# A change to a kernel

A Trainium2 kernel in raw Bass. Each change is traced through the code before it is run; then its result is given, and at the end why.

## The inputs

From the reference program:

~~~python
kernel_name = 'mk_cond_resid_d2_seqx_r8_a7a738'
~~~

The reference program's inputs, by name, type and shape:

~~~text
x: float32 [32, 128, 128]
condB_tauraws: float32 [32]
cond_256: float32 [32, 32]
condB_bn2: float32 [32]
cond_1024: float32 [32, 128]
itok_Sx32_0_1023: int32 [128, 32]
condB_uprev: float32 [32]
mask_SxS_bk0: bool [128, 128]
mask_Sx32_bk1: bool [128, 32]
L0_cond_tau_ctx: float32 []
L0_cond_Wg: float32 [128, 256]
L0_cond_bg: float32 [128]
L0_cond_Wn1: float32 [32, 128]
L0_cond_bn1: float32 [32]
L0_cond_Wsoma: float32 [128, 128]
L0_cond_bsoma: float32 [128]
L0_cond_Wtemp: float32 [128, 128]
L0_cond_btemp: float32 [128]
L0_cond_Wout: float32 [128, 128]
L0_cond_gamma: float32 [128]
L0_cond_beta: float32 [128]
L1_cond_Wq: float32 [128, 128]
L1_cond_bq: float32 [128]
L1_cond_Wk: float32 [128, 128]
L1_cond_bk: float32 [128]
L1_cond_Wv: float32 [128, 128]
L1_cond_bv: float32 [128]
L1_cond_Wo: float32 [128, 128]
L1_cond_bo: float32 [128]
~~~

## The kernel

This version passes the check below. Parts that the changes do not touch are left out, as marked.

~~~python
from contextlib import ExitStack
import numpy as np
import concourse.bass as bass
from concourse import mybir
F32 = mybir.dt.float32
BF16 = mybir.dt.bfloat16
I32 = mybir.dt.int32
U8 = mybir.dt.uint8
ALU = mybir.AluOpType
ACT = mybir.ActivationFunctionType
AX_X = mybir.AxisListType.X
P = 128
B = 32
GB = 4
G = B // GB
W = GB * P
D = 32
Q = 8
NCH = P // Q
NJ = NCH * D // P
H = 16
DH = P // H
K_SPARSE = 32
TERMS_Q = (0, 1, 0, 2, 1, 0)
TERMS_K = (0, 0, 1, 0, 1, 2)
NT = len(TERMS_Q)
KR = NT * DH
SLOT = 64
NU = H // 2
NZ = H // 4
BIG = 1.0e30
NT_RING = 8
SHIFTED_BY_POOL = (1, 2)
MOVED_BY_DVE = (1, 3)
SCALE = float(1.0 / np.sqrt(np.float32(DH)))
WCOLS = ["wg_x", "wg_ctx", "wsoma", "wtemp", "wout", "wq", "wk", "wv", "wo"]
COLS = ["bg", "bsoma", "btemp", "bq", "bk", "bmod", "bn1", "tau4"]
C_WN1 = len(COLS)
C_BLEND = C_WN1 + D
C_COLS = C_BLEND + D
R_TAU = 4 * P
R_U = R_TAU + D + 1
R_END = R_U + B
C_LT, C_LTM = 0, P
C_A = 2 * P
C_AM = C_A + NCH * D
C_P = C_AM + NCH * D
C_PM = C_P + D
C_T = C_PM + D
C_K = C_T + Q
C_END = C_K + P
VEC_STEPS = ["neg_abs_tau", "neg_relu_tau", "gate_biases", "mod_bias", "q_bias", "k_bias", "ones0", "ones1",
# ... lines 53 to 57 left out
ACT_STEPS = ["exp_tau", "softplus", "lt", "exp_blend", "decay_p", "apow", "decay_a", "exp_u", "w_a", "w_b3"]
def vec(name):
    return VEC_STEPS.index(name) + 1
def scal(name):
    return ACT_STEPS.index(name) + 1
def build(nc, x, w, wn2, cols, rows, consts, ident_in, idx, masks, out):
    with ExitStack() as ctx:
        def sb(name, shape, dt=F32):
            return ctx.enter_context(nc.sbuf_tensor(name, shape, dt))
        def sem(name):
            return ctx.enter_context(nc.semaphore(name))
        ident_sb = sb("ident_sb", [P, P])
        ident = ident_sb[:]
        w_sb = sb("w_sb", [P, len(WCOLS), P])
        wt = {n: w_sb[:, k, :] for k, n in enumerate(WCOLS)}
        wn2_sb = sb("wn2_sb", [D + 1, P])
        cols_sb = sb("cols_sb", [P, C_COLS])
# ... lines 75 to 101 left out
        x1b_all = sb("x1b_all", [P, B, P])
# ... lines 103 to 112 left out
        ARENA = 20 * W * 2 + 4 * W
        arena = sb("arena", [P, ARENA])
        at = [0]
        def take(n):
            at[0] += n
            assert at[0] <= ARENA, at[0]
            return arena[:, at[0] - n:at[0]]
# ... lines 120 to 152 left out
        oT = [take(W) for _ in range(2)]
        vx = [take(H * D).rearrange("p (h e) -> p h e", h=H) for _ in range(2)]
        nbias = [take(P) for _ in range(2)]
        dtmp = take(P)
        attn = [take(P) for _ in range(2)]
        attnT = [take(P) for _ in range(2)]
        yout = [take(W).rearrange("p (b c) -> p b c", b=GB) for _ in range(2)]
# ... lines 160 to 172 left out
        ps = [ctx.enter_context(nc.psum_tensor(f"ps{u}", [P, 4, W], F32)) for u in range(2)]
        def bank(u, k):
            return ps[u][:, k, :]
        names = (
            "small_loaded const_loaded x_loaded0 x_loaded1 w_loaded idx_loaded vec_step act_step blend_turned "
# ... lines 178 to 183 left out
            "a_done stack_loaded0 stack_loaded1 logits_begun score_ps negt_ready shifted prob_ready probT_ps "
            "probT_act probT_dve pv_ps oT_ready on_ps rden_ready attn_ready attnT_ps attnT_ready y_ps y_ready "
            "y_stored0 y_stored1 lncnt_ready neg_lc_ready v_copied bias_a bias_ready vx_zeroed ")
        s = {n: sem(n) for n in names.split()}
        block = ctx.enter_context(nc.Block())
        def at_start(i, m, before):
            return isinstance(i, int) and 2 * i + m < before
        def grp(i, m, k=1, c=0):
            return i * (2 * k) + (m * k + c)
        def group_cols(i, m):
            return bass.ds(i * (2 * W) + m * W, W)
        def group_rows(i, m):
            return bass.ds(i * (2 * GB) + m * GB, GB)
        def by_row(ap):
            return ap.rearrange("p (b c) -> p b c", b=GB)
        def each_row(ap):
            return ap.unsqueeze(1).broadcast_to([P, GB, P])
        def pipeline(eng, front, step, end):
            front(0, 0)
            step(0, 0)
            with eng.Fori(0, G // 2 - 1) as i:
                step(i, 1)
                step(i, 2)
            end()
        x_v = x.rearrange("b t c -> t b c")
        out_v = out.rearrange("b t c -> t b c")
        LAST = G // 2 - 1
        NB2 = 2 * GB
        EXPS = [1 if z in SHIFTED_BY_POOL else 4 for z in range(NZ)]
        def exps_of(i, c):
            return i * (sum(EXPS) * NB2) + (sum(EXPS) * (c // NZ) + sum(EXPS[:c % NZ]))
        def shifts_of(i, c):
            n = len(SHIFTED_BY_POOL)
            return i * (n * NB2) + (n * (c // NZ) + sum(z in SHIFTED_BY_POOL for z in range(c % NZ)))
        def probT_moved(eng, i, c):
            by_dve = c % NZ in MOVED_BY_DVE
            n = len(MOVED_BY_DVE) if by_dve else NZ - len(MOVED_BY_DVE)
            eng.wait_ge(s["probT_dve" if by_dve else "probT_act"],
                        i * (n * NB2) + (n * (c // NZ) + sum((z in MOVED_BY_DVE) == by_dve for z in range(c % NZ + 1))))
        @block.sync
        def _(sp):
            for dst, src, done in ((rows_sb[:], rows.broadcast_to([P, R_END]), "small_loaded"),
                                   (cols_sb[:], cols, "small_loaded"), (ident, ident_in, "small_loaded"),
                                   (by_row(xn[0]), x_v[:, 0:GB, :], "x_loaded0"), (c_sb, consts, "const_loaded"),
                                   (w_sb[:], w, "w_loaded"), (wn2_sb[:], wn2, "w_loaded"),
                                   (by_row(xn[1]), x_v[:, GB:2 * GB, :], "x_loaded1"),
                                   (idx_i[:], idx, "idx_loaded"), (masks_sb[:], masks, "idx_loaded")):
                sp.dma_start(dst, src).then_inc(s[done], 16)
            def load_x(i, m):
                sp.wait_ge(s["ctx_ps"], grp(i, m, 1, -1))
                sp.wait_ge(s["xb_ready"], grp(i, m, 1, -1))
                sp.dma_start(by_row(xn[m % 2]), x_v[:, group_rows(i, m), :]).then_inc(s[f"x_loaded{m % 2}"], 16)
            with sp.Fori(0, G // 2 - 1) as i:
                for m in (2, 3):
                    load_x(i, m)
            def load_stack(i, u):
                for which, (parts, terms) in enumerate(((q_parts, TERMS_Q), (k_parts, TERMS_K))):
                    for n, part in enumerate(terms):
                        for slot in range(2):
                            r0 = slot * SLOT + n * DH
                            dst = stack[u][which][r0:r0 + DH, :, :]
                            src = parts[slot * SLOT:(slot + 1) * SLOT, part, group_cols(i, u)]
                            sp.dma_start(dst, src).then_inc(s[f"stack_loaded{u}"], 16)
            def store(i, u):
                sp.wait_ge(s["y_ready"], i * NB2 + GB * (u + 1))
                sp.dma_start(out_v[:, group_rows(i, u), :], yout[u]).then_inc(s[f"y_stored{u}"], 16)
            sp.wait_ge(s["out_ps"], G - 1)
            load_stack(0, 0)
            sp.wait_ge(s["a_done"], 4)
            load_stack(0, 1)
            with sp.Fori(0, G // 2 - 1) as i:
                for u in range(2):
                    sp.wait_ge(s["score_ps"], i * (NZ * NB2) + NZ * GB * (u + 1))
                    load_stack(i + 1, u)
                    store(i, u)
            for u in range(2):
                store(G // 2 - 1, u)
            sp.wait_ge(s["y_stored0"], 16 * G // 2)
            sp.wait_ge(s["y_stored1"], 16 * G // 2)
        @block.tensor
        def _(pe):
            pe.wait_ge(s["small_loaded"], 48)
            pe.wait_ge(s["vec_step"], vec("blend_4"))
            pe.transpose(bank(1, 0)[:, 0:P], bl_4, ident).then_inc(s["blend_turned"], 1)
            def four(out_bank, lhs, rhs, done):
                for b in range(GB):
                    cs = slice(b * P, b * P + P)
                    mm = pe.matmul(out_bank[:, cs], lhs(cs), rhs(cs), start=True, stop=True)
                mm.then_inc(s[done], 1)
            def turned(out_bank, src, done):
                for b in range(GB):
                    cs = slice(b * P, b * P + P)
                    mm = pe.transpose(out_bank[:, cs], src[:, cs], ident)
                mm.then_inc(s[done], 1)
            def f_inputs(i, m):
                u = m % 2
                pe.wait_ge(s[f"x_loaded{u}"], i * 16 + 16 * (m // 2 + 1))
                if not at_start(i, m, 2):
                    pe.wait_ge(s["temporal_ready"], grp(i, m, 1, -1))
                turned(bank(u, 0), xn[u], "xT_ps")
                if at_start(i, m, 1):
                    pe.wait_ge(s["vec_step"], vec("lt"))
                four(bank(u, 1), lambda cs: xn[u][:, cs], lambda cs: lt[:], "ctx_ps")
            def f_dense(i, m):
                u = m % 2
                if at_start(i, m, 1):
                    pe.wait_ge(s["w_loaded"], 32)
                if not at_start(i, m, 2):
                    pe.wait_ge(s["ln_ready"], grp(i, m, GB, -GB))
                pe.wait_ge(s["xT_ready"], grp(i, m, 1, 1))
                pe.matmul(bank(u, 3)[0:D, :], wn1, xT[u], start=True, stop=True).then_inc(s["h1_ps"], 1)
                pe.matmul(bank(u, 0), wt["wsoma"], xT[u], start=True, stop=True).then_inc(s["soma_ps"], 1)
                pe.matmul(bank(u, 2), wt["wg_x"], xT[u], start=True, stop=False)
                pe.wait_ge(s["ctx_ready"], grp(i, m, 1, 1))
                pe.matmul(bank(u, 2), wt["wg_ctx"], ctxT[u], start=False, stop=True).then_inc(s["wg_ps"], 1)
            def f_modulation(i, m):
                u = m % 2
                pe.wait_ge(s["h1_ready"], grp(i, m, 1, 1))
                pe.matmul(bank(u, 1), wn2_sb[0:D, :], h1T[u][0:D, :], start=True, stop=True).then_inc(s["modT_ps"], 1)
                for b in range(GB):
                    mm = pe.matmul(bank(u, 3)[:, b * D:b * D + D], h1T[u][0:D + 1, b * P:b * P + P],
                                   wn2_sb[:, 0:D], start=True, stop=True)
                mm.then_inc(s["modn_ps"], 1)
            def f_gated(i, m):
                u = m % 2
                pe.wait_ge(s["gated_ready"], grp(i, m, 1, 1))
                turned(bank(u, 2), gT[u], "gn_ps")
# ... lines 311 to 325 left out
            def b_states(i, m):
                u = m % 2
                pe.wait_ge(s["gn_ready"], grp(i, m, 1, 1))
                for j in range(NJ):
# ... lines 330 to 336 left out
                    for b in range(GB):
# ... lines 338 to 340 left out
                        mm = pe.matmul(bank(u, 2 + j % 2)[:, cs], mod_a[u][:, b * W + j * P:b * W + j * P + P],
                                       gn[u][:, cs], start=True, stop=True)
                    mm.then_inc(s["state_ps"], 1)
            def b_cross(i, m):
                u = m % 2
                pe.wait_ge(s["prod_ready"], grp(i, m, Q, Q))
                pe.wait_ge(s["bh_ready"], grp(i, m, NJ, NJ))
                for j in range(NJ):
                    mm = pe.matmul(bank(u, 0)[32 * j:32 * j + 32, :], decay_p[:], bh[u][:, j, :],
                                   start=True, stop=True)
                mm.then_inc(s["cross_ps"], 1)
            def b_crossT(i, m):
                u = m % 2
                pe.wait_ge(s["cross_ready"], grp(i, m, 1, 1))
                turned(bank(u, 1), crn[u], "crossT_ps")
            def b_gate(i, m):
                u = m % 2
                pe.wait_ge(s["temporal_ready"], grp(i, m, 1, 1))
                pe.matmul(bank(u, 2), wt["wtemp"], temporalT[u], start=True, stop=True).then_inc(s["temp_ps"], 1)
            def b_out(i, m):
                u = m % 2
                if at_start(i, m, 1):
                    pe.wait_ge(s["vec_step"], vec("w_out"))
                pe.wait_ge(s["mixed_ready"], grp(i, m, 1, 1))
                four(bank(u, 3), lambda cs: sg[u][:, cs], lambda cs: wt["wout"], "out_ps")
            def c_x1T(i, m):
                u = m % 2
                pe.wait_ge(s["x1_ready"], grp(i, m, 1, 1))
                pe.wait_ge(s["modn_tanh"], (G if isinstance(i, int) and 2 * i + m > G - 3 else grp(i, m, 1, 3)))
                pe.wait_ge(s["ln_ready"], grp(i, m, GB, GB))
                turned(bank(u, 3), x1g[u], "x1T_ps")
            def c_qk(i, m):
                u = m % 2
                pe.wait_ge(s["gn_ready"], (G if isinstance(i, int) and 2 * i + m > G - 3 else grp(i, m, 1, 3)))
                pe.wait_ge(s["temp_tanh"], grp(i, m, 1, 1))
                pe.wait_ge(s["x1T_ready"], grp(i, m, 1, 1))
                pe.matmul(bank(u, 2), wt["wq"], x1T, start=True, stop=True).then_inc(s["q_ps"], 1)
                pe.matmul(bank(u, 3), wt["wk"], x1T, start=True, stop=True).then_inc(s["k_ps"], 1)
            def c_v(i, m):
                u = m % 2
                pe.wait_ge(s["qk_f_ready"], grp(i, m, 2, 1))
                four(bank(u, 2), lambda cs: x1T[:, cs], lambda cs: wt["wv"], "v_ps")
            def front(i, m):
                f_inputs(i, m)
                f_dense(i, m)
                f_modulation(i, m)
                f_gated(i, m)
                f_lags(i, m, range(Q))
            def step(i, m):
                f_inputs(i, m + 1)
                b_states(i, m)
                f_dense(i, m + 1)
                b_cross(i, m)
                f_modulation(i, m + 1)
                b_crossT(i, m)
                f_gated(i, m + 1)
                if not at_start(i, m, 1):
                    c_x1T(i, m - 1)
                f_lags(i, m + 1, range(0, 4))
                b_gate(i, m)
                if not at_start(i, m, 1):
                    c_qk(i, m - 1)
                f_lags(i, m + 1, range(4, 6))
                b_out(i, m)
                if not at_start(i, m, 1):
                    c_v(i, m - 1)
                f_lags(i, m + 1, range(6, Q))
            def end():
                b_states(LAST, 1)
                c_x1T(LAST, 0)
# ... lines 411 to 418 left out
                c_v(LAST, 1)
            pipeline(pe, front, step, end)
            pe.wait_ge(s["v_stored"], G)
            pe.sem_inc(s["a_done"], 1)
            pe.wait_ge(s["a_done"], 4)
            def scores(i, n, z):
                u, b = n // GB % 2, n % GB
                if z == 0 and b == 0:
                    pe.wait_ge(s[f"stack_loaded{u}"], i * (16 * 4 * NT) + 16 * 4 * NT * (1 + n // NB2))
                c = NZ * n + z
                if isinstance(i, int) and NZ * NB2 * i + c < 2:
                    pass
                else:
                    pe.wait_ge(s["negt_ready"], i * (4 * NZ * NB2) + 4 * (c - 1))
                for k in range(4):
                    r0, tile = SLOT * (z % 2), 4 * (z // 2) + k
                    mm = pe.matmul(ps[0][:, c % 2, k * P:k * P + P],
                                   stack[u][0][r0:r0 + KR, tile, b * P:b * P + P],
                                   stack[u][1][r0:r0 + KR, tile, b * P:b * P + P], start=True, stop=True)
                mm.then_inc(s["score_ps"], 1)
            def turn(i, n, z):
                c = NZ * n + z
                pe.wait_ge(s["prob_ready"], exps_of(i, c + 1))
                if not (isinstance(i, int) and NZ * NB2 * i + c < 2):
                    probT_moved(pe, i, c - 2)
                for k in range(4):
                    mm = pe.transpose(ps[0][:, 2 + c % 2, k * P:k * P + P], prob[c % 4][:, k * P:k * P + P], ident)
                mm.then_inc(s["probT_ps"], 1)
            def values(i, n, z):
                c = NZ * n + z
                probT_moved(pe, i, c)
                if z == 0:
                    pe.wait_ge(s["v_copied"], i * NB2 + (n + 1))
                    if not (isinstance(i, int) and NB2 * i + n < 1):
                        pe.wait_ge(s["oT_ready"], i * NB2 + n)
                for k in range(4):
                    mm = pe.matmul(ps[1][32 * k:32 * k + 32, 0, z * P:z * P + P], vx[n % 2][:, 4 * z + k, :],
                                   probT[c % 2][:, k * P:k * P + P], start=True, stop=True)
                mm.then_inc(s["pv_ps"], 1)
            def turn_o(i, n):
                pe.wait_ge(s["oT_ready"], i * NB2 + (n + 1))
                if not (isinstance(i, int) and NB2 * i + n < 1):
                    pe.wait_ge(s["attn_ready"], i * NB2 + n)
                for z in range(NZ):
                    mm = pe.transpose(ps[1][:, 1, z * P:z * P + P], oT[n % 2][:, z * P:z * P + P], ident)
                mm.then_inc(s["on_ps"], 1)
            def turn_attn(i, n):
                pe.wait_ge(s["attn_ready"], i * NB2 + (n + 1))
                if not (isinstance(i, int) and NB2 * i + n < 1):
                    pe.wait_ge(s["attnT_ready"], i * NB2 + n)
                pe.transpose(ps[1][:, 2, 0:P], attn[n % 2], ident).then_inc(s["attnT_ps"], 1)
            def project(i, n):
                pe.wait_ge(s["attnT_ready"], i * NB2 + (n + 1))
                if not (isinstance(i, int) and NB2 * i + n < 1):
                    pe.wait_ge(s["y_ready"], i * NB2 + n)
                pe.matmul(ps[1][:, 3, 0:P], attnT[n % 2], wt["wo"], start=True, stop=True).then_inc(s["y_ps"], 1)
            def step(i, n, last=False, first=False):
                for z in range(NZ):
                    if not last:
                        scores(i, n + 1, z)
                    turn(i, n, z)
                    if not first and z == 0:
                        turn_o(i, n - 1)
                    if not first and z == 2:
                        turn_attn(i, n - 1)
                    if z >= 1:
                        values(i, n, z - 1)
                    if not first and z == 3:
                        project(i, n - 1)
                values(i, n, NZ - 1)
            for z in range(NZ):
                scores(0, 0, z)
            for n in range(2):
                step(0, n, first=(n == 0))
            with pe.Fori(0, B // NB2 - 1) as i:
                for n in range(2, 2 + NB2):
                    step(i, n)
            for n in range(2, NB2):
                step(B // NB2 - 1, n, last=(n == NB2 - 1))
            turn_o(B // NB2 - 1, NB2 - 1)
            turn_attn(B // NB2 - 1, NB2 - 1)
            project(B // NB2 - 1, NB2 - 1)
        @block.scalar
        def _(act):
            act.wait_ge(s["small_loaded"], 48)
            act.wait_ge(s["vec_step"], vec("neg_abs_tau"))
            act.activation(sp_b, sp_a, ACT.Exp).then_inc(s["act_step"], 1)
            act.wait_ge(s["act_step"], scal("exp_tau"))
            act.activation(sp_c, sp_b, ACT.Ln, bias=1.0).then_inc(s["act_step"], 1)
            act.wait_ge(s["const_loaded"], 16)
            act.wait_ge(s["vec_step"], vec("log_decay"))
            act.activation(exp_lt, c_sb[:, C_LT:C_LT + P], ACT.Exp, scale=lna[:, D + 1:D + 2])\
                .then_inc(s["act_step"], 1)
            act.wait_ge(s["vec_step"], vec("blend_negmax"))
# ... lines 513 to 518 left out
            def f_inputs(i, m):
                u = m % 2
                act.wait_ge(s["xT_ps"], grp(i, m, 1, 1))
                act.activation(xT[u], bank(u, 0), ACT.Copy).then_inc(s["xT_ready"], 1)
                act.wait_ge(s["ctx_ps"], grp(i, m, 1, 1))
                act.activation(ctxT[u], bank(u, 1), ACT.Copy).then_inc(s["ctx_ready"], 1)
            def f_dense(i, m):
                u = m % 2
# ... lines 527 to 535 left out
            def f_modulation(i, m):
                u = m % 2
                act.wait_ge(s["modT_ps"], grp(i, m, 1, 1))
                act.activation(thd[u], bank(u, 1), ACT.Tanh, bias=hb[:, 2:3], scale=0.5).then_inc(s["modT_tanh"], 1)
                act.wait_ge(s["modn_ps"], grp(i, m, 1, 1))
                act.activation(thn[u], bank(u, 3)[:, 0:P], ACT.Tanh, scale=0.5).then_inc(s["modn_tanh"], 1)
                act.wait_ge(s["modT_ready"], grp(i, m, 1, 1))
                act.activation(mod_pa[u][:], modT[u], ACT.Copy).then_inc(s["mod_part1"], 1)
            def f_gated(i, m):
                u = m % 2
                act.wait_ge(s["gn_ps"], grp(i, m, 1, 1))
                act.activation(gn[u], bank(u, 2), ACT.Copy).then_inc(s["gn_ready"], 1)
                act.activation(mod_pb[u][64:96, :], modT[u][64:96, :], ACT.Copy).then_inc(s["mod_part1b"], 1)
            def b_cross(i, m):
                u = m % 2
                act.wait_ge(s["cross_ps"], grp(i, m, 1, 1))
                act.activation(crn[u], bank(u, 0), ACT.Copy).then_inc(s["cross_ready"], 1)
            def b_gate(i, m):
                u = m % 2
                act.wait_ge(s["temp_ps"], grp(i, m, 1, 1))
                act.activation(tg[u], bank(u, 2), ACT.Tanh, bias=hb[:, 1:2], scale=0.5).then_inc(s["temp_tanh"], 1)
            def c_x1T(i, m):
                u = m % 2
                act.wait_ge(s["x1T_ps"], grp(i, m, 1, 1))
                if not at_start(i, m, 1):
                    act.wait_ge(s["v_ps"], grp(i, m, 1, 0))
                act.activation(x1T, bank(u, 3), ACT.Copy).then_inc(s["x1T_ready"], 1)
            def c_qk(i, m):
                u = m % 2
# ... lines 565 to 571 left out
                for n, parts in enumerate((q_parts, k_parts)):
                    act.wait_ge(s["qk_f_ready"], grp(i, m, 2, n + 1))
                    act.activation(parts[:, 0, group_cols(i, m)], qk_f[n], ACT.Copy).then_inc(s["part1_ready"], 1)
            def front(i, m):
                f_inputs(i, m)
                f_dense(i, m)
                act.wait_ge(s["vec_step"], vec("w_lag"))
                act.activation(lag_a[:], w_lag, ACT.Copy).then_inc(s["act_step"], 1)
                act.activation(lag_b[96:128], w_lag[96:128], ACT.Copy).then_inc(s["act_step"], 1)
                f_modulation(i, m)
                f_gated(i, m)
            def step(i, m):
                f_inputs(i, m + 1)
                f_dense(i, m + 1)
                b_cross(i, m)
                f_modulation(i, m + 1)
                f_gated(i, m + 1)
                if not at_start(i, m, 1):
                    c_x1T(i, m - 1)
                b_gate(i, m)
                if not at_start(i, m, 1):
                    c_qk(i, m - 1)
            def end():
                c_x1T(LAST, 0)
                b_cross(LAST, 1)
                c_qk(LAST, 0)
                b_gate(LAST, 1)
                c_x1T(LAST, 1)
                c_qk(LAST, 1)
            pipeline(act, front, step, end)
            act.wait_ge(s["vec_step"], vec("cnt_one"))
            act.activation(lncnt[:], cnt1[:], ACT.Ln).then_inc(s["lncnt_ready"], 1)
            act.wait_ge(s["part1_ready"], 2 * G)
            act.sem_inc(s["a_done"], 1)
            act.wait_ge(s["a_done"], 4)
            def exps(i, n, z):
                c = NZ * n + z
                if not (isinstance(i, int) and NZ * NB2 * i + c < 4):
                    act.wait_ge(s["probT_ps"], i * (NZ * NB2) + (c - 3))
                if z in SHIFTED_BY_POOL:
                    act.wait_ge(s["shifted"], shifts_of(i, c + 1))
                    act.activation(prob[c % 4], neg_t[c % NT_RING], ACT.Exp, scale=-1.0).then_inc(s["prob_ready"], 1)
                    return
                for k in range(4):
                    act.wait_ge(s["negt_ready"], i * (4 * NZ * NB2) + (4 * c + k + 1))
                    act.activation(prob[c % 4][:, k * P:k * P + P], neg_t[c % NT_RING][:, k * P:k * P + P], ACT.Exp,
                                   bias=neg_max[:, n % 2, 4 * z + k:4 * z + k + 1], scale=-1.0)\
                        .then_inc(s["prob_ready"], 1)
            def move(i, n, z):
                c = NZ * n + z
                act.wait_ge(s["probT_ps"], i * (NZ * NB2) + (c + 1))
                if not (isinstance(i, int) and NZ * NB2 * i + c < 2):
                    act.wait_ge(s["pv_ps"], i * (NZ * NB2) + (c - 1))
                act.activation(probT[c % 2], ps[0][:, 2 + c % 2, :], ACT.Copy).then_inc(s["probT_act"], 1)
            def move_o(i, n):
                act.wait_ge(s["pv_ps"], i * (NZ * NB2) + NZ * (n + 1))
                act.activation(oT[n % 2], ps[1][:, 0, :], ACT.Copy).then_inc(s["oT_ready"], 1)
            def move_attn(i, n):
                act.wait_ge(s["attnT_ps"], i * NB2 + (n + 1))
                act.activation(attnT[n % 2], ps[1][:, 2, 0:P], ACT.Copy).then_inc(s["attnT_ready"], 1)
            def step(i, n, last=False, first=False):
                for z in range(NZ):
                    if z not in MOVED_BY_DVE:
                        move(i, n, z)
                    if not first and z == 2:
                        move_attn(i, n - 1)
                    if not last:
                        exps(i, n + 1, z)
                move_o(i, n)
            for z in range(NZ):
                exps(0, 0, z)
            for n in range(2):
                step(0, n, first=(n == 0))
            with act.Fori(0, B // NB2 - 1) as i:
                for n in range(2, 2 + NB2):
                    step(i, n)
            for n in range(2, NB2):
                step(B // NB2 - 1, n, last=(n == NB2 - 1))
            move_attn(B // NB2 - 1, NB2 - 1)
        @block.vector
        def _(dve):
            count = [0]
            def pro(name, ins):
                count[0] += 1
                assert VEC_STEPS[count[0] - 1] == name, name
                ins.then_inc(s["vec_step"], 1)
                dve.wait_ge(s["vec_step"], count[0])
            for n in range(2):
                dve.memset(mod_pb[n][0:64, :], 0.0).then_inc(s["half_set"], 1)
            dve.memset(lag_b[0:64], 0.0).then_inc(s["half_set"], 1)
            dve.wait_ge(s["small_loaded"], 48)
            dve.tensor_copy(tau34[:, 0:D], rows_sb[:, R_TAU:R_TAU + D]).then_inc(s["half_set"], 1)
            dve.tensor_copy(tau34[:, D:D + 1], col["tau4"]).then_inc(s["half_set"], 1)
# ... lines 665 to 715 left out
                pro("use", dve.tensor_scalar(use_b[:], lam, 1.0, None, ALU.is_ge))
# ... lines 717 to 725 left out
            def chunks(ap, a, b):
                return ap.rearrange("p (n q) -> p n q", q=Q)[:, :, a:b]
            def packed(ap, lag):
                return ap[:, 0:(W // Q) * (Q - lag)].rearrange("p (n q) -> p n q", q=Q - lag)
            def f_gated(i, m):
                u = m % 2
                dve.wait_ge(s["xT_ready"], grp(i, m, 1, 1))
                dve.wait_ge(s["gate_tanh"], grp(i, m, 1, 1))
                dve.scalar_tensor_tensor(gT[u], th[u], 1.0, xT[u], ALU.add, ALU.mult).then_inc(s["gated_ready"], 1)
# ... lines 735 to 760 left out
            def b_states(i, m):
                u = m % 2
                for j in range(NJ):
                    dve.wait_ge(s["state_ps"], grp(i, m, NJ, j + 1))
                    dve.tensor_tensor(by_row(bh[u][:, j, :]), by_row(bank(u, 2 + j % 2)), each_row(half_bw[:]),
                                      ALU.mult).then_inc(s["bh_ready"], 1)
            def b_temporal(i, m):
                u = m % 2
                dve.wait_ge(s["lag_added"], grp(i, m, Q - 1, Q - 1))
                dve.wait_ge(s["crossT_ps"], grp(i, m, 1, 1))
                dve.tensor_tensor(temporalT[u], bank(u, 1), acc[u], ALU.add).then_inc(s["temporal_ready"], 1)
            def b_mixed(i, m):
                u = m % 2
                dve.wait_ge(s["temp_tanh"], grp(i, m, 1, 1))
                dve.scalar_tensor_tensor(sg[u], tg[u], 1.0, somaT[u], ALU.add, ALU.mult)\
                    .then_inc(s["mixed_ready"], 1)
# ... lines 777 to 788 left out
            def b_norm(i, m):
                u = m % 2
                dve.wait_ge(s["rstd_ready"], grp(i, m, 1, 1))
                for b in range(GB):
                    cs = slice(b * P, b * P + P)
                    dve.tensor_scalar(ln[u][:, cs], bank(u, 3)[:, cs], moments[:, u, b, 0:1], rstd[:, u, b:b + 1],
                                      ALU.subtract, ALU.mult).then_inc(s["ln_ready"], 1)
# ... lines 796 to 807 left out
            def c_values(i, m):
                u = m % 2
                dve.wait_ge(s["v_ps"], grp(i, m, 1, 1))
                dve.tensor_tensor(v_all[:, group_rows(i, m), :], by_row(bank(u, 2)), each_row(bv), ALU.add)\
                    .then_inc(s["v_stored"], 1)
            def front(i, m):
                f_gated(i, m)
                f_modulation(i, m)
                f_lags(i, m, range(Q))
                late_tables()
            def step(i, m):
                b_states(i, m)
                f_gated(i, m + 1)
                f_modulation(i, m + 1)
                b_temporal(i, m)
                f_lags(i, m + 1, range(0, 4))
                b_mixed(i, m)
                f_lags(i, m + 1, range(4, 6))
                if not at_start(i, m, 1):
                    c_values(i, m - 1)
                f_lags(i, m + 1, range(6, Q))
                b_moments(i, m)
                if not at_start(i, m, 1):
                    c_split(i, m - 1)
                b_norm(i, m)
            def end():
                b_states(LAST, 1)
                b_temporal(LAST, 1)
                c_values(LAST, 0)
                b_mixed(LAST, 1)
                b_moments(LAST, 1)
                c_split(LAST, 0)
                b_norm(LAST, 1)
                c_values(LAST, 1)
                c_split(LAST, 1)
            pipeline(dve, front, step, end)
            dve.wait_ge(s["lncnt_ready"], 1)
            dve.tensor_tensor(neg_lc[:], cnt[1][:], lncnt[:], ALU.subtract).then_inc(s["neg_lc_ready"], 1)
# ... lines 846 to 848 left out
            def logits(i, n, z):
                c = NZ * n + z
                if z == 0:
                    dve.wait_ge(s["bias_ready"], i * NB2 + (n + 1))
                if not (isinstance(i, int) and NZ * NB2 * i + c < NT_RING):
                    dve.wait_ge(s["prob_ready"], exps_of(i, c - NT_RING + 1))
                dve.wait_ge(s["score_ps"], i * (NZ * NB2) + (c + 1))
                dve.sem_inc(s["logits_begun"], 1)
                for k in range(4):
                    cs = slice(k * P, k * P + P)
                    h = 4 * z + k
                    dve.tensor_tensor_reduce(out=neg_t[c % NT_RING][:, cs], in0=ps[0][:, c % 2, cs], in1=nbias[n % 2],
                                             scale=1.0, scalar=3.0e38, op0=ALU.add, op1=ALU.min,
                                             accum_out=neg_max[:, n % 2, h:h + 1]).then_inc(s["negt_ready"], 1)
            def move(i, n, z):
                c = NZ * n + z
                if not (isinstance(i, int) and NZ * NB2 * i + c < 2):
                    dve.wait_ge(s["pv_ps"], i * (NZ * NB2) + (c - 1))
                dve.wait_ge(s["probT_ps"], i * (NZ * NB2) + (c + 1))
                dve.tensor_copy(probT[c % 2], ps[0][:, 2 + c % 2, :]).then_inc(s["probT_dve"], 1)
            def normalise(i, n):
                dve.wait_ge(s["on_ps"], i * NB2 + (n + 1))
                o = ps[1][:, 1, :].rearrange("p (h e) -> p h e", e=D)
                dve.reciprocal(rden[:, n % 2, :], o[:, :, DH]).then_inc(s["rden_ready"], 1)
                dve.wait_ge(s["rden_ready"], i * NB2 + (n + 1))
                dve.tensor_tensor(attn[n % 2].rearrange("p (h e) -> p h e", e=DH), o[:, :, 0:DH],
                                  rden[:, n % 2, :].unsqueeze(2).broadcast_to([P, H, DH]), ALU.mult)\
                    .then_inc(s["attn_ready"], 1)
            def result(i, n):
                dve.wait_ge(s["y_ps"], i * NB2 + (n + 1))
                u, b = n // GB % 2, n % GB
                if b == 0 and not (isinstance(i, int) and NB2 * i + n < NB2):
                    dve.wait_ge(s[f"y_stored{u}"], i * 16 + 16 * (n // NB2))
                dve.tensor_tensor(yout[u][:, b, :], ps[1][:, 3, 0:P], x1b_all[:, i * NB2 + n, :]
                                  if isinstance(i, int) else x1b_all[:, bass.ds(i * NB2 + n, 1), :]
                                  .rearrange("p a c -> p (a c)"), ALU.add).then_inc(s["y_ready"], 1)
            def step(i, n, last=False):
                for z in range(NZ):
                    if not last:
                        logits(i, n + 1, z)
                    if z in MOVED_BY_DVE:
                        move(i, n, z)
                    if z == 0 and not (isinstance(i, int) and NB2 * i + n < 2):
                        result(i, n - 2)
                    if z == 1 and not (isinstance(i, int) and NB2 * i + n < 1):
                        normalise(i, n - 1)
            for z in range(NZ):
                logits(0, 0, z)
            for n in range(2):
                step(0, n)
            with dve.Fori(0, B // NB2 - 1) as i:
                for n in range(2, 2 + NB2):
                    step(i, n)
            for n in range(2, NB2):
                step(B // NB2 - 1, n, last=(n == NB2 - 1))
            result(B // NB2 - 1, NB2 - 2)
            normalise(B // NB2 - 1, NB2 - 1)
            result(B // NB2 - 1, NB2 - 1)
        @block.gpsimd
        def _(pool):
            pool.memset(minus_half[:], -0.5).then_inc(s["x1b_ready"], 1)
            pool.wait_ge(s["x1b_ready"], 1)
            pool.wait_ge(s["small_loaded"], 48)
            def f_inputs(i, m):
                u = m % 2
                if not at_start(i, m, 2):
                    pool.wait_ge(s["x1_ready"], grp(i, m, 1, -1))
                pool.wait_ge(s[f"x_loaded{u}"], i * 16 + 16 * (m // 2 + 1))
                pool.tensor_tensor(by_row(xb[u]), by_row(xn[u]), each_row(beta), ALU.add).then_inc(s["xb_ready"], 1)
            def f_decayed(i, m, rows_):
# ... lines 919 to 935 left out
            def b_rstd(i, m):
                u = m % 2
                pool.wait_ge(s["vareps_ready"], grp(i, m, 1, 1))
                pool.tensor_tensor(rstd[:, u, :], vareps[:, u, :], minus_half[:], ALU.pow).then_inc(s["rstd_ready"], 1)
            def c_residual(i, m):
                u = m % 2
                pool.wait_ge(s["ln_ready"], grp(i, m, GB, GB))
                pool.tensor_tensor(by_row(ln[u]), by_row(ln[u]), each_row(gamma), ALU.mult)\
                    .then_inc(s["scaled_ready"], 1)
                pool.wait_ge(s["scaled_ready"], grp(i, m, 1, 1))
                pool.wait_ge(s["xb_ready"], grp(i, m, 1, 1))
                pool.tensor_tensor(x1g[u], ln[u], xb[u], ALU.add).then_inc(s["x1_ready"], 1)
            def c_keep(i, m):
                u = m % 2
                pool.wait_ge(s["x1_ready"], grp(i, m, 1, 1))
                pool.tensor_tensor(x1b_all[:, group_rows(i, m), :], by_row(x1g[u]), each_row(bo), ALU.add)\
                    .then_inc(s["x1b_ready"], 1)
            def front(i, m):
                f_inputs(i, m)
                f_decayed(i, m, range(0, 2))
                f_lags(i, m)
                f_decayed(i, m, range(2, GB))
            def step(i, m):
                if not at_start(i, m, 1):
                    c_residual(i, m - 1)
                f_inputs(i, m + 1)
                f_decayed(i, m + 1, range(0, 2))
                f_lags(i, m + 1)
                b_rstd(i, m)
                f_decayed(i, m + 1, range(2, GB))
                if not at_start(i, m, 1):
                    c_keep(i, m - 1)
            def end():
                c_residual(LAST, 0)
                b_rstd(LAST, 1)
                c_keep(LAST, 0)
                c_residual(LAST, 1)
                c_keep(LAST, 1)
            pipeline(pool, front, step, end)
            pool.wait_ge(s["x1b_ready"], G + 1)
            pool.sem_inc(s["a_done"], 1)
            pool.wait_ge(s["a_done"], 4)
            for n in range(2):
                pool.memset(vx[n], 0.0).then_inc(s["vx_zeroed"], 1)
            for n in range(2):
                pool.wait_ge(s["vx_zeroed"], n + 1)
                pool.memset(vx[n][:, :, DH:DH + 1], 1.0).then_inc(s["vx_zeroed"], 1)
            pool.wait_ge(s["vx_zeroed"], 4)
            def row_of(ap, i, n):
                return ap[:, i * NB2 + n:i * NB2 + n + 1] if isinstance(i, int) else ap[:, bass.ds(i * NB2 + n, 1)]
            def prepare_bias(i, n):
                first = isinstance(i, int) and NB2 * i + n < 2
                if not first:
                    pool.wait_ge(s["negt_ready"], i * (4 * NZ * NB2) + 4 * NZ * (n - 1))
                if isinstance(i, int) and NB2 * i + n == 0:
                    pool.wait_ge(s["neg_lc_ready"], 1)
                else:
                    pool.wait_ge(s["bias_ready"], i * NB2 + n)
                pool.tensor_tensor(nbias[n % 2], neg_lc[:], row_of(use_b, i, n).broadcast_to([P, P]), ALU.mult)\
                    .then_inc(s["bias_a"], 1)
                pool.tensor_tensor(dtmp, not_prior[:], row_of(dense_lam, i, n).broadcast_to([P, P]), ALU.mult)\
                    .then_inc(s["bias_a"], 1)
                pool.wait_ge(s["bias_a"], i * (2 * NB2) + 2 * (n + 1))
                pool.tensor_tensor(nbias[n % 2], nbias[n % 2], dtmp, ALU.add).then_inc(s["bias_ready"], 1)
            def prepare_values(i, n):
                if not (isinstance(i, int) and NB2 * i + n < 2):
                    pool.wait_ge(s["pv_ps"], i * (NZ * NB2) + NZ * (n - 1))
                v = v_all[:, i * NB2 + n, :] if isinstance(i, int) else \
                    v_all[:, bass.ds(i * NB2 + n, 1), :].rearrange("p a c -> p (a c)")
                pool.tensor_copy(vx[n % 2][:, :, 0:DH], v.rearrange("p (h e) -> p h e", e=DH))\
                    .then_inc(s["v_copied"], 1)
            def shift(i, n, z):
                c = NZ * n + z
                pool.wait_ge(s["negt_ready"], i * (4 * NZ * NB2) + 4 * (c + 1))
                t4 = neg_t[c % NT_RING].rearrange("p (h k) -> p h k", h=4)
                pool.tensor_tensor(t4, t4, neg_max[:, n % 2, 4 * z:4 * z + 4].unsqueeze(2).broadcast_to([P, 4, P]),
                                   ALU.subtract).then_inc(s["shifted"], 1)
            def step(i, n):
                end = isinstance(i, int) and NB2 * i + n
                for z in SHIFTED_BY_POOL:
                    if end < B - 1:
                        shift(i, n + 1, z)
                    if z == SHIFTED_BY_POOL[0] and end < B - 2:
                        prepare_bias(i, n + 2)
                if end < B - 2:
                    prepare_values(i, n + 2)
            for n in range(2):
                prepare_bias(0, n)
                prepare_values(0, n)
            for z in SHIFTED_BY_POOL:
                shift(0, 0, z)
            for n in range(2):
                step(0, n)
            with pool.Fori(0, B // NB2 - 1) as i:
                for n in range(2, 2 + NB2):
                    step(i, n)
            for n in range(2, NB2):
                step(B // NB2 - 1, n)
_ORDER = ["x", "w", "wn2", "cols", "rows", "consts", "ident", "idx", "masks"]
def shape_constants():
    c = np.zeros((P, C_END), np.float32)
    r = np.arange(P)
    lag = r[None, :] - r[:, None]
    c[:, C_LT:C_LT + P] = np.maximum(lag, 0)
    c[:, C_LTM:C_LTM + P] = lag >= 0
    to_start = np.repeat(np.arange(NCH) * Q, D)[None, :] - r[:, None]
    c[:, C_A:C_A + NCH * D] = np.maximum(to_start, 0)
    c[:, C_AM:C_AM + NCH * D] = to_start > 0
    inside = np.arange(D)[None, :] - (r // D * Q)[:, None]
    c[:, C_P:C_P + D] = np.clip(inside, 0, Q)
    c[:, C_PM:C_PM + D] = (inside >= 0) & (inside < Q)
    c[:, C_T:C_T + Q] = np.arange(Q)[None, :]
    c[:, C_K:C_K + P] = r[None, :]
    return c
def kernel(x, condB_tauraws, cond_256, condB_bn2, cond_1024, itok_Sx32_0_1023, condB_uprev, mask_SxS_bk0,
           mask_Sx32_bk1, L0_cond_tau_ctx, L0_cond_Wg, L0_cond_bg, L0_cond_Wn1, L0_cond_bn1, L0_cond_Wsoma,
           L0_cond_bsoma, L0_cond_Wtemp, L0_cond_btemp, L0_cond_Wout, L0_cond_gamma, L0_cond_beta, L1_cond_Wq,
           L1_cond_bq, L1_cond_Wk, L1_cond_bk, L1_cond_Wv, L1_cond_bv, L1_cond_Wo, L1_cond_bo):
    import concourse.bacc as bacc
    from concourse.bass_utils import run_bass_kernel_spmd
    def arr(a):
        return np.asarray(a)
    order = np.arange(P).reshape(NZ // 2, 2, 4, DH).transpose(1, 3, 0, 2).reshape(P)
    wg = arr(L0_cond_Wg).T
# ... lines 1060 to 1063 left out
    bn2 = np.tile(arr(condB_bn2), four)
    columns = {"bg": L0_cond_bg, "bsoma": L0_cond_bsoma, "btemp": L0_cond_btemp, "bq": arr(L1_cond_bq)[order],
               "bk": arr(L1_cond_bk)[order], "bmod": bn2, "bn1": np.tile(arr(L0_cond_bn1), four),
               "tau4": np.tile(taus, four)}
    arrays = {
        "x": arr(x),
        "w": np.stack(weights, axis=1),
        "wn2": np.concatenate([np.tile(arr(cond_256).T, (1, four)), bn2[None, :]]),
# ... lines 1072 to 1082 left out
    for name in _ORDER:
        a = np.ascontiguousarray(arrays[name])
        ins[f"in_{name}"] = a
        args.append(nc.dram_tensor(f"in_{name}", a.shape, mybir.dt.from_np(a.dtype), kind="ExternalInput").ap())
    out = nc.dram_tensor("out", (B, P, P), F32, kind="ExternalOutput").ap()
# ... lines 1088 to 1090 left out
~~~

## The check

Each version is built for the chip and then run in the instruction-level simulator with its race detector on. The run must end, and the outputs must be finite and agree with the reference within bounds. A version can fail by a data race, a semaphore race, a deadlock, NaN or inf, wrong values, a read of memory that it has not written, or a refusal by the build. The simulator fills memory that was never written with NaN and refuses most reads of bytes that still belong to an earlier tile.

## Change 1, to the kernel above

~~~diff
--- before.py
+++ after.py
@@ -30,8 +30,8 @@
 NZ = H // 4
 BIG = 1.0e30
 NT_RING = 8
-SHIFTED_BY_POOL = (1, 2)
-MOVED_BY_DVE = (1, 3)
+SHIFTED_BY_POOL = (0, 1, 3)
+MOVED_BY_DVE = (1,)
 SCALE = float(1.0 / np.sqrt(np.float32(DH)))
 WCOLS = ["wg_x", "wg_ctx", "wsoma", "wtemp", "wout", "wq", "wk", "wv", "wo"]
 COLS = ["bg", "bsoma", "btemp", "bq", "bk", "bmod", "bn1", "tau4"]
@@ -209,6 +209,17 @@
         out_v = out.rearrange("b t c -> t b c")
         LAST = G // 2 - 1
         NB2 = 2 * GB
+        PEELED = 4
+        def row_no(i, n):
+            return NB2 * i + n if isinstance(i, int) else PEELED
+        def over_rows(eng, step):
+            for n in range(PEELED):
+                step(0, n)
+            with eng.Fori(0, B // NB2 - 1) as i:
+                for n in range(PEELED, PEELED + NB2):
+                    step(i, n)
+            for n in range(PEELED, NB2):
+                step(B // NB2 - 1, n)
         EXPS = [1 if z in SHIFTED_BY_POOL else 4 for z in range(NZ)]
         def exps_of(i, c):
             return i * (sum(EXPS) * NB2) + (sum(EXPS) * (c // NZ) + sum(EXPS[:c % NZ]))
@@ -449,10 +460,10 @@
                 probT_moved(pe, i, c)
                 if z == 0:
                     pe.wait_ge(s["v_copied"], i * NB2 + (n + 1))
-                    if not (isinstance(i, int) and NB2 * i + n < 1):
-                        pe.wait_ge(s["oT_ready"], i * NB2 + n)
+                    if row_no(i, n) >= 2:
+                        pe.wait_ge(s["oT_ready"], i * NB2 + (n - 1))
                 for k in range(4):
-                    mm = pe.matmul(ps[1][32 * k:32 * k + 32, 0, z * P:z * P + P], vx[n % 2][:, 4 * z + k, :],
+                    mm = pe.matmul(ps[1][32 * k:32 * k + 32, n % 2, z * P:z * P + P], vx[n % 2][:, 4 * z + k, :],
                                    probT[c % 2][:, k * P:k * P + P], start=True, stop=True)
                 mm.then_inc(s["pv_ps"], 1)
             def turn_o(i, n):
@@ -460,41 +471,39 @@
                 if not (isinstance(i, int) and NB2 * i + n < 1):
                     pe.wait_ge(s["attn_ready"], i * NB2 + n)
                 for z in range(NZ):
-                    mm = pe.transpose(ps[1][:, 1, z * P:z * P + P], oT[n % 2][:, z * P:z * P + P], ident)
+                    mm = pe.transpose(ps[1][:, 2, z * P:z * P + P], oT[n % 2][:, z * P:z * P + P], ident)
                 mm.then_inc(s["on_ps"], 1)
             def turn_attn(i, n):
                 pe.wait_ge(s["attn_ready"], i * NB2 + (n + 1))
                 if not (isinstance(i, int) and NB2 * i + n < 1):
                     pe.wait_ge(s["attnT_ready"], i * NB2 + n)
-                pe.transpose(ps[1][:, 2, 0:P], attn[n % 2], ident).then_inc(s["attnT_ps"], 1)
+                pe.transpose(ps[1][:, 3, 0:P], attn[n % 2], ident).then_inc(s["attnT_ps"], 1)
             def project(i, n):
                 pe.wait_ge(s["attnT_ready"], i * NB2 + (n + 1))
                 if not (isinstance(i, int) and NB2 * i + n < 1):
                     pe.wait_ge(s["y_ready"], i * NB2 + n)
-                pe.matmul(ps[1][:, 3, 0:P], attnT[n % 2], wt["wo"], start=True, stop=True).then_inc(s["y_ps"], 1)
-            def step(i, n, last=False, first=False):
+                pe.matmul(ps[1][:, 3, P:2 * P], attnT[n % 2], wt["wo"], start=True, stop=True).then_inc(s["y_ps"], 1)
+            def step(i, n):
                 for z in range(NZ):
-                    if not last:
-                        scores(i, n + 1, z)
                     turn(i, n, z)
-                    if not first and z == 0:
-                        turn_o(i, n - 1)
-                    if not first and z == 2:
-                        turn_attn(i, n - 1)
+                    row, quad = n + 1 + (z + 1) // NZ, (z + 1) % NZ
+                    if row_no(i, row) < B:
+                        scores(i, row, quad)
                     if z >= 1:
                         values(i, n, z - 1)
-                    if not first and z == 3:
-                        project(i, n - 1)
-                values(i, n, NZ - 1)
-            for z in range(NZ):
-                scores(0, 0, z)
-            for n in range(2):
-                step(0, n, first=(n == 0))
-            with pe.Fori(0, B // NB2 - 1) as i:
-                for n in range(2, 2 + NB2):
-                    step(i, n)
-            for n in range(2, NB2):
-                step(B // NB2 - 1, n, last=(n == NB2 - 1))
+                    elif row_no(i, n) >= 1:
+                        values(i, n - 1, NZ - 1)
+                    if z == 1 and row_no(i, n) >= 1:
+                        turn_o(i, n - 1)
+                    if z == 1 and row_no(i, n) >= 2:
+                        project(i, n - 2)
+                    if z == 3 and row_no(i, n) >= 1:
+                        turn_attn(i, n - 1)
+            for c in range(NZ + 1):
+                scores(0, c // NZ, c % NZ)
+            over_rows(pe, step)
+            values(B // NB2 - 1, NB2 - 1, NZ - 1)
+            project(B // NB2 - 1, NB2 - 2)
             turn_o(B // NB2 - 1, NB2 - 1)
             turn_attn(B // NB2 - 1, NB2 - 1)
             project(B // NB2 - 1, NB2 - 1)
@@ -625,28 +634,26 @@
                 act.activation(probT[c % 2], ps[0][:, 2 + c % 2, :], ACT.Copy).then_inc(s["probT_act"], 1)
             def move_o(i, n):
                 act.wait_ge(s["pv_ps"], i * (NZ * NB2) + NZ * (n + 1))
-                act.activation(oT[n % 2], ps[1][:, 0, :], ACT.Copy).then_inc(s["oT_ready"], 1)
+                act.activation(oT[n % 2], ps[1][:, n % 2, :], ACT.Copy).then_inc(s["oT_ready"], 1)
             def move_attn(i, n):
                 act.wait_ge(s["attnT_ps"], i * NB2 + (n + 1))
-                act.activation(attnT[n % 2], ps[1][:, 2, 0:P], ACT.Copy).then_inc(s["attnT_ready"], 1)
-            def step(i, n, last=False, first=False):
+                act.activation(attnT[n % 2], ps[1][:, 3, 0:P], ACT.Copy).then_inc(s["attnT_ready"], 1)
+            def step(i, n):
                 for z in range(NZ):
                     if z not in MOVED_BY_DVE:
                         move(i, n, z)
-                    if not first and z == 2:
-                        move_attn(i, n - 1)
-                    if not last:
-                        exps(i, n + 1, z)
-                move_o(i, n)
-            for z in range(NZ):
+                    if z == 0 and row_no(i, n) >= 1:
+                        move_o(i, n - 1)
+                    if z == 0 and row_no(i, n) >= 2:
+                        move_attn(i, n - 2)
+                    row, quad = n + (z + 3) // NZ, (z + 3) % NZ
+                    if row_no(i, row) < B:
+                        exps(i, row, quad)
+            for z in range(3):
                 exps(0, 0, z)
-            for n in range(2):
-                step(0, n, first=(n == 0))
-            with act.Fori(0, B // NB2 - 1) as i:
-                for n in range(2, 2 + NB2):
-                    step(i, n)
-            for n in range(2, NB2):
-                step(B // NB2 - 1, n, last=(n == NB2 - 1))
+            over_rows(act, step)
+            move_o(B // NB2 - 1, NB2 - 1)
+            move_attn(B // NB2 - 1, NB2 - 2)
             move_attn(B // NB2 - 1, NB2 - 1)
         @block.vector
         def _(dve):
@@ -868,7 +875,7 @@
                 dve.tensor_copy(probT[c % 2], ps[0][:, 2 + c % 2, :]).then_inc(s["probT_dve"], 1)
             def normalise(i, n):
                 dve.wait_ge(s["on_ps"], i * NB2 + (n + 1))
-                o = ps[1][:, 1, :].rearrange("p (h e) -> p h e", e=D)
+                o = ps[1][:, 2, :].rearrange("p (h e) -> p h e", e=D)
                 dve.reciprocal(rden[:, n % 2, :], o[:, :, DH]).then_inc(s["rden_ready"], 1)
                 dve.wait_ge(s["rden_ready"], i * NB2 + (n + 1))
                 dve.tensor_tensor(attn[n % 2].rearrange("p (h e) -> p h e", e=DH), o[:, :, 0:DH],
@@ -879,28 +886,22 @@
                 u, b = n // GB % 2, n % GB
                 if b == 0 and not (isinstance(i, int) and NB2 * i + n < NB2):
                     dve.wait_ge(s[f"y_stored{u}"], i * 16 + 16 * (n // NB2))
-                dve.tensor_tensor(yout[u][:, b, :], ps[1][:, 3, 0:P], x1b_all[:, i * NB2 + n, :]
+                dve.tensor_tensor(yout[u][:, b, :], ps[1][:, 3, P:2 * P], x1b_all[:, i * NB2 + n, :]
                                   if isinstance(i, int) else x1b_all[:, bass.ds(i * NB2 + n, 1), :]
                                   .rearrange("p a c -> p (a c)"), ALU.add).then_inc(s["y_ready"], 1)
-            def step(i, n, last=False):
+            def step(i, n):
                 for z in range(NZ):
-                    if not last:
+                    if row_no(i, n + 1) < B:
                         logits(i, n + 1, z)
                     if z in MOVED_BY_DVE:
                         move(i, n, z)
-                    if z == 0 and not (isinstance(i, int) and NB2 * i + n < 2):
+                    if z == 2 and row_no(i, n) >= 1:
+                        normalise(i, n - 1)
+                    if z == 3 and row_no(i, n) >= 2:
                         result(i, n - 2)
-                    if z == 1 and not (isinstance(i, int) and NB2 * i + n < 1):
-                        normalise(i, n - 1)
             for z in range(NZ):
                 logits(0, 0, z)
-            for n in range(2):
-                step(0, n)
-            with dve.Fori(0, B // NB2 - 1) as i:
-                for n in range(2, 2 + NB2):
-                    step(i, n)
-            for n in range(2, NB2):
-                step(B // NB2 - 1, n, last=(n == NB2 - 1))
+            over_rows(dve, step)
             result(B // NB2 - 1, NB2 - 2)
             normalise(B // NB2 - 1, NB2 - 1)
             result(B // NB2 - 1, NB2 - 1)
@@ -1011,26 +1012,19 @@
                 pool.tensor_tensor(t4, t4, neg_max[:, n % 2, 4 * z:4 * z + 4].unsqueeze(2).broadcast_to([P, 4, P]),
                                    ALU.subtract).then_inc(s["shifted"], 1)
             def step(i, n):
-                end = isinstance(i, int) and NB2 * i + n
                 for z in SHIFTED_BY_POOL:
-                    if end < B - 1:
+                    if row_no(i, n + 1) < B:
                         shift(i, n + 1, z)
-                    if z == SHIFTED_BY_POOL[0] and end < B - 2:
+                    if z == SHIFTED_BY_POOL[0] and row_no(i, n + 2) < B:
                         prepare_bias(i, n + 2)
-                if end < B - 2:
+                if row_no(i, n + 2) < B:
                     prepare_values(i, n + 2)
             for n in range(2):
                 prepare_bias(0, n)
                 prepare_values(0, n)
             for z in SHIFTED_BY_POOL:
                 shift(0, 0, z)
-            for n in range(2):
-                step(0, n)
-            with pool.Fori(0, B // NB2 - 1) as i:
-                for n in range(2, 2 + NB2):
-                    step(i, n)
-            for n in range(2, NB2):
-                step(B // NB2 - 1, n)
+            over_rows(pool, step)
 _ORDER = ["x", "w", "wn2", "cols", "rows", "consts", "ident", "idx", "masks"]
 def shape_constants():
     c = np.zeros((P, C_END), np.float32)
~~~

### Trace

1. The hunks, in order.
 - Constants: `SHIFTED_BY_POOL` becomes (0, 1, 3), `MOVED_BY_DVE` becomes (1,).
 - New `row_no` and `over_rows`: rows 0-3 are peeled, then three trips of n = 4..11, then i = 3 with n = 4..7.
 - PE `values`: writes `ps[1]` bank n % 2; the `oT_ready` wait is one row looser.
 - PE `turn_o`: bank 2. `turn_attn`: bank 3, columns 0:P. `project`: bank 3, columns P:2P.
 - PE `step`: scores run five quads ahead; `values` z = 3, `turn_o`, `project` and `turn_attn` are shifted.
 - ACT `move_o` and `move_attn`: new banks and slots; `exps` three quads ahead.
 - DVE: `normalise` reads bank 2, at z = 2; `result` reads bank 3, columns P:2P, at z = 3.
 - Pool `step`: `row_no` tests, three shifts per row.

2. Row coverage. `over_rows` gives rows 0-3, then 8i + 4..11 for i = 0..2 (rows 4-27), then 24 + 4..7 (rows 28-31). Inside the loop `row_no` returns 4, so every `>= 1`, `>= 2` and `< B` test is true. The furthest lookahead there is row 27 + 2 = 29. In the tail, row 31 gives rows 32 and 33, which the tests skip. All 32 rows are covered once.

3. Counts. `EXPS` is [1, 1, 4, 1], so 7 per row; `shifts_of` counts 3 per row. ACT issues exps c = 0, 1, 2, then slot (n, z) issues c = 4n + z + 3, in order. `probT_moved` counts DVE 1 and ACT 3 per row: c = 3 wants `probT_act` 3 and c = 1 wants `probT_dve` 1. PE's scores run c = 0..4, then 4n + z + 5, in order. All agree with the increments.

4. Are scores too early for their bank? `scores(c)` waits `negt_ready` 4(c-1), so logits(c-2) has left bank c % 2. For c = 4 in the prologue that is 12, met by logits 0..2, which need only scores 0..2. Stack loads: row 8, z = 0 needs `stack_loaded0` at 768. SP reloads after `score_ps` 16, which is rows 0-3. That closes.

5. Rings. `prob[c % 4]`: `exps(c)` waits `probT_ps` c-3, so turn(c-4) is done. `neg_t` and `neg_max`: logits(c) waits the exps of c-8, that is row n-2 of the same parity, and those exps follow the Pool shifts through `shifted`. `probT[c % 2]`: both movers wait `pv_ps` c-1, so values(c-2) is done. These close.

6. PV banks. `values(n, 0)` waits `oT_ready` n-1, so move_o(n-2) has read bank n % 2. For n = 2 the value is 1, move_o(0). `move_o(n)` waits `pv_ps` 4(n+1). Bank 2: `turn_o(n)` waits `attn_ready` n, so normalise(n-1) has read it. `oT`, `attn` and `attnT` are reused two rows later, behind `pv_ps`, `on_ps` and `attnT_ps`, each raised by PE after the older reader. MATMULs complete in program order by the Trainium skill's TensorE page. Closed.

7. A cycle? Pool stops at prepare_values(n+2) in step n until values(n, 3), which PE issues in step n+1, z = 0. Before it PE needs prob(n+1, 0), whose shift Pool did earlier, and `scores(n+2, 1)` needs logits(n+1, 3), which needs nothing later from Pool. values(n, 3) needs ACT's move(n, 3), in step n. `project(n-2)` needs move_attn(n-2), in ACT step n, z = 0, after move_o(n-1), fed by values(n-1, 3) earlier on PE. In the tail, project(30) follows values(31, 3), then turn_o(31), turn_attn(31); DVE's result(30), normalise(31) match. No cycle appears.

8. `y_stored` in the loop: result(i, 4) waits `y_stored1` at 16i, which is 0 on trip 0; result(i, 8) waits `y_stored0` at 16i + 16. In the tail result(3, 4) waits 48, three stores of u = 1. Closed.

9. Bank 3 now has two users. Does something separate PE's write of attnT from DVE's read of y? PE in step n issues project(n-2) at z = 1 and `turn_attn(i, n - 1)` at z = 3. DVE in step n issues normalise(n-1) at z = 2, then logits(n+1, 3), then result(n-2), which reads `ps[1][:, 3, P:2 * P]`. `turn_attn(n-1)` waits `attn_ready` n, raised by normalise(n-1), and `attnT_ready` n-1, raised by ACT. Neither follows result(n-2).

10. Could an earlier PE wait cover it? In z = 3 turn(n, 3) waits prob(n, 3) and a mover; scores(n+2, 0), c = 4n + 8, waits `negt_ready` 4(4n + 7), satisfied by logits(n+1, 2), one quad short of logits(n+1, 3); values(n, 2) waits ACT's move. Take n = 2: result(0) comes after logits(3, 3), while turn_attn(1) needs only logits up to (3, 2). The first PE wait beyond result(0) is `y_ready` 1 in project(1), step 3. So the pair is unordered on every middle row. The columns differ, but the PSUM page of the Trainium skill says that a TensorE write and a VectorE access in one bank and quadrant collide even at disjoint columns. Both use all 128 partitions.

11. Overlap in time is plausible: from normalise's end DVE has four logits ops, then result; PE has a turn, four score matmuls and four value matmuls, then turn_attn. ACT's move_attn(n-1) comes in its step n+1 and may also meet result(n-2). The old code gave attnT and y separate banks.

12. Reverse side: project(n-2) waits `attnT_ready` n-1, so ACT has left bank 3, and turn_attn(n-1) is later on PE. That side is ordered. The accumulate flags do no harm, as every write starts afresh.

13. Weighing: counts, rings and waits agree, and no value fault or cycle was found. The one fault is PE's turn_attn(n-1) against DVE's result(n-2) in `ps[1]` bank 3, with no wait between. The bytes are disjoint, so the report depends on the check treating the bank as the unit. The forecast is a PSUM bank conflict.

Verdict before the run: it fails with a data race (chance of passing: 30 in 100).

### Result

The version failed with a data race.

~~~text
PsumBankConflict: PSUM bank conflict (core 0): DVE READ(ps1) and the earlier PE WRITE(ps1) both use PSUM bank 7, partitions 0-31, and nothing orders them: the earlier instruction is PE instruction #780 and engine DVE is only synchronized with PE instructions through #763.
Prior Instruction I-1101 :  PE Matmult wait:S[attnT_ready]>=1 out=[dt.float32@ps1_set+1536:[[2048, 128], [1, 128]]] in=[dt.float32@ident_sb_set:[[128, 128], [1, 128]], dt.float32@arena_set+17920:[[22528, 128], [1, 128]]] start_tensor_calc=True stop_tensor_calc=True is_transpose=True tile_size=(128, 128) tile_position=(0, 0)  update:S[attnT_ps]++1
Current Instruction I-4027 : DVE TensorTensor wait:S[y_ps]>=1 out=[dt.float32@arena_set+18304:[[22528, 128], [1, 128]]] in=[dt.float32@ps1_set+1664:[[2048, 128], [1, 128]], dt.float32@x1b_all_set:[[4096, 128], [1, 128]]] op=AluOpType.add  update:S[y_ready]++1
~~~

## Trying a fix

Steps 9 and 10 found it. Bank 7 is `ps[1]` bank 3; PE #780, waiting `attnT_ready` 1, is turn_attn(1); DVE's reader, waiting `y_ps` 1, is result(0). DVE knows PE only through #763. `turn_attn` must wait for the previous row's `y_ready`, which also holds back ACT's later read.

~~~diff
--- before.py
+++ after.py
@@ -478,4 +478,6 @@
                 if not (isinstance(i, int) and NB2 * i + n < 1):
                     pe.wait_ge(s["attnT_ready"], i * NB2 + n)
+                if row_no(i, n) >= 1:
+                    pe.wait_ge(s["y_ready"], i * NB2 + n)
                 pe.transpose(ps[1][:, 3, 0:P], attn[n % 2], ident).then_inc(s["attnT_ps"], 1)
             def project(i, n):
~~~

Bank 3 then runs turn_attn, move_attn, project, result, one row at a time. The new risk is a cycle: turn_attn(n-1) now needs result(n-2), behind logits(n+1, 3) and normalise(n-1). Their scores(n+1, 3), turn_o(n-1) and project(n-2) all precede it on PE. In the tail turn_attn(31) needs result(30), fed by project(30) already issued. Counts match; a second fault hidden by the first remains the smaller risk. Chance of passing: 88 in 100.

The patched version passed the check.

The run bears out the cause and the forecast; the patched version was not run on a chip. The patch cures the fault and adds no needless order: `turn_attn(n-1)` now follows `result(n-2)`, and ACT's `move_attn(n-1)` follows through `attnT_ps`. It gives up the overlap of those PE and ACT uses of bank 3 with `result(n-2)`. The older `y_ready` wait in `project` is now redundant but harmless.

## Why change 1 failed

The deciding rule is on the Trainium skill's PSUM page: accesses by two engines to one bank and quadrant must be ordered, even at disjoint columns. Before the change `turn_attn` wrote `ps[1]` bank 2 and `result` read bank 3, so separate banks protected the pair and it needed no wait. That page measured such overlaps as errors with wrong data, so a chip would be harmed whenever the two coincide; not run.

The trace in hindsight. Steps 9 and 10 decided it, with the right pair and row.

Step 10 is false in "The first PE wait beyond result(0) is `y_ready` 1 in project(1), step 3". `scores(4, 2)`, c = 18, precedes that `project` in step 3, z = 1, and waits `negt_ready` 68, which is `logits(4, 0)`, a DVE instruction after `result(0)`. It still comes after `turn_attn(1)`, so the finding stands.

Step 13's "The one fault" leaves out step 11's pair: `move_attn(n-1)` on ACT is likewise unordered against `result(n-2)`, likely a second conflict. The patched version orders it through `turn_attn`.

The result settles step 13's doubt: the check goes by the bank and the partitions (here bank 7, partitions 0-31), though the bytes are disjoint. The finding rested on no left-out line.

To carry over. When a change moves two PSUM users into one bank and they share a quadrant, check every pair of accesses there by two different engines, two reads included, and see that waits order them one way or the other, since disjoint columns do not separate them.
